# A change to a kernel

A Trainium2 kernel in raw Bass. Each change is traced through the code before it is run; then its result is given, and at the end why.

## The inputs

From the reference program:

~~~python
kernel_name = 'mk_flamingo_gated_d1_seqx_r8_1c1614'
~~~

The reference program's inputs, by name, type and shape:

~~~text
x: float32 [64, 128, 128]
ctx_512: float32 [64, 77, 64]
g_xattn: float32 [1]
g_ffn: float32 [1]
L0_xattn_Wq: float32 [128, 128]
L0_xattn_bq: float32 [128]
L0_xattn_Wk: float32 [64, 128]
L0_xattn_bk: float32 [128]
L0_xattn_Wv: float32 [64, 128]
L0_xattn_bv: float32 [128]
L0_xattn_Wo: float32 [128, 128]
L0_xattn_bo: float32 [128]
L0_ffn_Wg: float32 [128, 8]
L0_ffn_bg: float32 [8]
L0_ffn_W1: float32 [8, 128, 512]
L0_ffn_b1: float32 [8, 512]
L0_ffn_W2: float32 [8, 512, 128]
L0_ffn_b2: float32 [8, 128]
~~~

## The kernel

This version passes the check below. Parts that the changes do not touch are left out, as marked.

~~~python
from contextlib import ExitStack
import concourse.bass as bass
from concourse import mybir
F32 = mybir.dt.float32
F32R = mybir.dt.float32r
BF16 = mybir.dt.bfloat16
I32 = mybir.dt.int32
ALU = mybir.AluOpType
ACT = mybir.ActivationFunctionType
AX = mybir.AxisListType
HEADS = 16
DK = 8
EPS = 1e-5
HI = 64
LK = 78
def at(eng, sem, value):
    if not isinstance(value, int) or value > 0:
        eng.wait_ge(sem, value)
def flamingo(nc, x, ctx_in, g_xattn, g_ffn, Wq, bq, Wk, bk, Wv, bv, Wo, bo, Wg, bg, W1, b1, W2, b2, out):
    B, T, D = x.shape
    KV, DC = ctx_in.shape[1:]
    CB = 4
# ... lines 23 to 25 left out
    HALF = HEADS // 2
    RK = KV - HI
    RR = HALF * RK
    CH = 4
    PAIR = 2 * DK
    CT = 2 * PAIR
    SCALE = float(1.0 / (DK ** 0.5))
    E, _, F = W1.shape
    FC = F // 128
    TILE = 256
    SUB = TILE // 128
# ... lines 37 to 51 left out
    with es:
        routed = nc.dram_tensor("routed", (E * REGION + E * TILE, D + 1), F32, kind="Internal").ap()
        expert_out = nc.dram_tensor("expert_out", (2 * B * T + 2 * E * TILE, D), F32, kind="Internal").ap()
        def sb(name, shape, dt=F32):
            return es.enter_context(nc.sbuf_tensor(name, shape, dt))
        def ps(name, shape, dt=F32):
            return es.enter_context(nc.psum_tensor(name, shape, dt))
        def sem(name):
            return es.enter_context(nc.semaphore(name))
        ident = sb("ident", [128, 128])
        neg_ident = sb("neg_ident", [128, 128], F32R)
        restmask = sb("restmask", [RR, HALF * DK])
# ... lines 64 to 69 stand in the diff
        gate = sb("gate", [128, 2])
        xs = sb("xs", [T, B, D])
        arena = sb("arena", [128, E * (BUNDLE + F)])
        experts = arena[:, 0:E * BUNDLE].rearrange("p (e c) -> p e c", e=E)
# ... lines 74 to 81 stand in the diff
        qst = sb("qst", [D, 2, 2, T], F32R)
        mx = sb("mx", [T, 2, HALF], F32R)
        p = sb("p", [T, 2, HALF * KV])
        pt = sb("pt", [128, 2, (CH + 1) * T])
        oT = sb("oT", [128, 2 * T])
        rden = sb("rden", [T, HALF, 2])
# ... lines 88 to 102 left out
        before = sb("before", [T, T], BF16)
# ... lines 104 to 148 left out
            if len(dims) == 2:
                return view.rearrange("p (a b) -> p a b", b=dims[1])
            return view.rearrange("p (a b c) -> p a b c", b=dims[1], c=dims[2])
# ... lines 152 to 158 stand in the diff
        xg = part(late, O_XG, 2, SUB, D + 1)
        yb = part(late, O_YB, Y_DEEP, SUB, D)
        late_keys = km[:, :, :, :, :, :].rearrange("p u t b r k -> p (u t b r k)")
# ... lines 162 to 168 left out
        misc_ps = ps("misc_ps", [128, 512])
        turned_rows = pair_ps[:, 1, T:4 * T]
        count_ps = s_ps[:, 2, CH * LK + 8:CH * LK + 8 + (XB + 1) * E]
        last_count_ps = av_ps[:, 0:(XB + 1) * E]
        table_ps = [misc_ps[0:1, 2 * T + 16:2 * T + 16 + 2 * TILES], av_ps[0:1, T:T + 2 * TILES]]
        st_ps = s_ps[:, :, :].rearrange("p (v c) n -> p v c n", v=2)
        const_made = sem("const_made")
# ... lines 176 to 181 stand in the diff
        gates_done = sem("gates_done")
        wo_scaled = sem("wo_scaled")
# ... lines 184 to 198 stand in the diff
        proj_ps = sem("proj_ps")
        qh_done = sem("qh_done")
        q_done = sem("q_done")
# ... lines 202 to 209 left out
        av_done = sem("av_done")
# ... lines 211 to 261 left out
        FIRST = -CB
# ... lines 263 to 266 left out
        SPARE_BANK = 3
        ALL_CONSTS = 19
        SPLIT = 16
# ... lines 270 to 275 stand in the diff
            with eng.Fori(0, TURNS) as i:
                for u in range(XB):
                    step(i * XB + (START * XB + u), u, i + START)
            for k in range(B - XB, LATE):
                step(k, k % XB, k // XB)
        def has(k, lag):
            return not isinstance(k, int) or 0 <= k - lag < B
        def has_turn(k):
            return has(k, 0) or has(k, 3) or has(k, 5)
        def group(u, turn):
            return turn - 1 if u >= 5 else turn - 2
        def has_group(k, u):
            return not isinstance(k, int) or 0 <= group(u, k // XB) < B // XB
        def row_of(u, turn, lag):
            j = (u - lag) % XB
            g = turn - 2 if u >= lag - 2 * XB else turn - 3
# ... lines 292 to 294 left out
        def quad(k, u, turn):
            late_half = u // CB
            return turn * 2 + (1 + late_half), turn + late_half, u % CB
        def has_quad(k):
            return not isinstance(k, int) or 0 <= k // CB + 1 < QUADS
        def half_of(u, lag):
            b = (u - lag) % XB
            return (b // CB) % 2, b % CB
# ... lines 303 to 312 left out
        def has_tile(k, lag):
            return not isinstance(k, int) or 0 <= k - lag < TILES
        @block.sync
        def _(sp):
            def load_ctx(c, u):
                if c >= 2:
                    sp.wait_ge(ctxT_ps, c - 1)
                src = ctx_in[c * CB:(c + 1) * CB]
                sp.dma_start(ctx_rows[:, u, :, 0:DC], src.rearrange("b p d -> p b d")).then_inc(ctx_rows_in[u], 16)
            def load_x(n):
                at(sp, x_in, 16 * n)
                sp.dma_start(xs[:, n * XB:(n + 1) * XB, :],
                             x[n * XB:(n + 1) * XB].rearrange("b p d -> p b d")).then_inc(x_in, 16)
            def mask_keys(c, u):
                sp.wait_ge(k_done, c + 1)
                if c == 0:
                    sp.wait_ge(masks_made, 6)
                elif c == 1:
                    sp.wait_ge(cleared, 2)
                else:
                    sp.wait_ge(s_done, 8 * (c - 1))
                for h in range(HEADS // 2 if c == 0 else HEADS):
                    rows = slice(h * DK, (h + 1) * DK)
# ... lines 336 to 341 stand in the diff
                    sp.dma_start(place, W1.rearrange("e d f -> d e f")).then_inc(w1_in, 16)
                if part == 2:
                    for c in range(FC):
                        sp.dma_start(experts[:, :, O_W2 + c * D:O_W2 + (c + 1) * D],
                                     W2[:, c * 128:(c + 1) * 128, :].rearrange("e p d -> p e d")).then_inc(experts_in, 16)
                if part == 3:
                    with nc.allow_non_contiguous_dma("one bias per partition"):
                        for c in range(FC):
                            sp.dma_start(experts[:, :, O_B1 + c],
                                         b1[:, c * 128:(c + 1) * 128].rearrange("e p -> p e")).then_inc(experts_in, 16)
                    sp.dma_start(experts[:, :, O_B2:BUNDLE], b2.partition_broadcast(128)).then_inc(experts_in, 16)
# ... lines 353 to 355 left out
            for c in range(QUADS):
                if c % 2 == 0 and c // 2 + 1 < LOADS:
                    load_x(c // 2 + 1)
# ... lines 359 to 364 stand in the diff
                idx = tile_table[0:1, table, 0, i:i + 1] if isinstance(i, int) else tile_table[0:1, table, 0, bass.ds(i, 1)]
                row = sp.value_load(idx, min_val=0, max_val=E * REGION + (E - 1) * TILE)
                if not isinstance(i, int) or i >= 2:
                    sp.wait_ge(xgT_ps, i - 1)
                    sp.wait_ge(row_first_done, i - 1)
                sp.dma_start(xg[:, u], routed[bass.ds(row, TILE), :].rearrange("(p s) d -> p s d", s=SUB)).then_inc(xg_in[u], 16)
            def fill(row, n):
                rows = routed[bass.ds(row, TILE), :].rearrange("(p s) d -> p s d", s=SUB)
                sp.dma_start(rows[:, :, 0:D], empty[:, :, :]).then_inc(filled, 16)
                with nc.allow_non_contiguous_dma("one place per row"):
                    sp.dma_start(rows[:, :, D:D + 1], empty_label[:, n, :].bitcast(F32).unsqueeze(2)).then_inc(filled, 16)
            sp.wait_ge(const_made, ALL_CONSTS)
            for n in range(E):
                fill(E * REGION + n * TILE, E + n)
            sp.wait_ge(table_done, 1)
            for u in range(ROWS_DEEP):
                sp.wait_ge(scattered[u], 32 * EARLY_GROUPS)
            for i in range(EARLY):
                load_tile(0, i, i % 2)
                if 14 <= i < 14 + E:
                    e = i - 14
                    if e == 0:
                        sp.wait_ge(fill_known, 1)
                    fill(sp.value_load(fill_row[0:1, e:e + 1], min_val=0, max_val=E * REGION - TILE), e)
            sp.wait_ge(filled, 16 * 4 * E)
            sp.wait_ge(table_done, 2)
            for u in range(ROWS_DEEP):
                sp.wait_ge(scattered[u], 32 * (B // ROWS_DEEP))
            load_tile(1, EARLY, EARLY % 2)
            with sp.Fori(0, (TILES - EARLY - 1) // 2) as i:
                for u in range(2):
                    load_tile(1, i * 2 + (u + EARLY + 1), (u + EARLY + 1) % 2)
            for u in range(Y_DEEP):
                sp.wait_ge(y_out[u], 16 * SUB * ((TILES - 1 - u) // Y_DEEP + 1))
            def load_picked(c, u):
                if not isinstance(c, int):
                    sp.wait_ge(res_done, (c - (PICKS - 1)) * RB)
# ... lines 402 to 409 left out
        def _(pool):
# ... lines 411 to 423 left out
            nc.gpsimd.memset(v_rest[:, :, :, :, :], 0.0).then_inc(cleared, 1)
            nc.gpsimd.memset(km[:, 1, :, :, :, :].bitcast(F32), 0.0).then_inc(cleared, 1)
# ... lines 426 to 453 left out
            def step(k, u, turn):
                if has_norm(k):
                    pool.wait_ge(var_done, k + 2)
                    if isinstance(k, int) and k == -1:
                        pool.wait_ge(masks_made, 4)
# ... lines 459 to 461 left out
                if has_norm(k):
                    first = 0 if has(k, 4) else 1
                    last = 2 if has(k, -1) else 1
                    rows = xs[:, k - 4:k - 3, :] if last == 1 else (
# ... lines 466 to 475 left out
                    nc.gpsimd.tensor_tensor(xn[:, u % 2, first:last, :], centred[:, first:last, :],
                                            rstd[:, k + 1, first:last].unsqueeze(2).broadcast_to([T, last - first, D]),
                                            ALU.mult).then_inc(xn_done, 1)
# ... lines 479 to 483 left out
                if has(k, 21):
                    b = k - 21
                    _, _, d, _ = row_of(u, turn, 21)
# ... lines 487 to 494 left out
                if isinstance(k, int):
# ... lines 496 to 513 left out
                for u in range(Y_DEEP):
                    results(i * Y_DEEP + (LATE_STEPS + u), (LATE_STEPS + u) % Y_DEEP)
        @block.scalar
# ... lines 517 to 524 stand in the diff
            act.dma_start(gate[:, 0:1], g_xattn.partition_broadcast(128)).then_inc(gates_done, 16)
            act.dma_start(gate[:, 1:2], g_ffn.partition_broadcast(128)).then_inc(gates_done, 16)
            act.dma_start(wo[:, :], Wo).then_inc(gates_done, 16)
# ... lines 528 to 530 left out
            def first_masks():
                act.wait_ge(k_done, 1)
                act.wait_ge(masks_made, 6)
                for h in range(HEADS // 2, HEADS):
                    rows = slice(h * DK, (h + 1) * DK)
                    act.dma_start(km[rows, 0, :, :, h % CH, 0:KV].bitcast(F32).rearrange("p t j k -> p (t j) k"),
                                  kst[rows, 0, :, :].bitcast(F32).rearrange("p t (j k) -> p (t j) k", k=KV)
                                  ).then_inc(km_in[0], 16)
            def scale_projection():
# ... lines 540 to 542 left out
                nc.scalar.activation(wo[:, :], wo[:, :], ACT.Copy, scale=gate[:, 0:1]).then_inc(wo_scaled, 1)
                nc.scalar.activation(bo_rows[:, :], bo_rows[:, :], ACT.Copy, scale=gate[:, 0:1]).then_inc(bo_scaled, 1)
                act.wait_ge(const_made, 2)
                nc.scalar.activation(neg_ident[:, :], ident[:, :], ACT.Copy, scale=-1.0).then_inc(wo_scaled, 1)
            def step(k, u, turn):
                def exponentials(x):
                    b = k - 1
                    act.wait_ge(less_done, 2 * b + (x + 1))
                    at(act, ptB_ps, 2 * b + (x - 1))
                    scores = s_ps[:, 2 * x:2 * x + 2, 0:CH * LK].rearrange("q t (r k) -> q t r k", k=LK)
                    nc.scalar.activation(p[:, x, 0:HALF * HI].rearrange("q (t r k) -> q t r k", t=2, k=HI),
                                         scores[:, :, :, 0:HI], ACT.Exp, scale=SCALE)
                    nc.scalar.activation(p[:, x, HALF * HI:HALF * KV].rearrange("q (t r k) -> q t r k", t=2, k=RK),
                                         scores[:, :, :, HI:KV], ACT.Exp, scale=SCALE).then_inc(exp_done, 1)
                def turned(b, x):
                    act.wait_ge(ptA_ps, 2 * b + (x + 1))
                    at(act, av_done, 2 * b + (x - 1))
                    nc.scalar.activation(pt[:, x, 0:CH * T], pair_ps[:, 0, :], ACT.Copy).then_inc(ptA_sb, 1)
                if has_quad(k):
                    c, pair, phase = quad(k, u, turn)
# ... lines 563 to 582 stand in the diff
                if has_turn(k):
                    first = 0 if has(k, 0) else (1 if has(k, 3) else 2)
                    last = 3 if has(k, 5) else (2 if has(k, 3) else 1)
                    act.wait_ge(turn_ps, k + 1)
                    nc.scalar.activation(tT[:, first * T:last * T], turned_rows[:, first * T:last * T],
                                         ACT.Copy).then_inc(turn_sb, 1)
                if has(k, 1):
                    exponentials(0)
                if has(k, 2):
                    act.wait_ge(av_done, 2 * k - 2)
                    at(act, back_ps, k - 2)
                    nc.scalar.activation(oT[:, :], av_ps[:, 0:2 * T], ACT.Copy).then_inc(sums_sb, 1)
                if has(k, 0):
                    act.wait_ge(proj_ps, k + 1)
                    at(act, s_done, 2 * k - 2)
                    nc.scalar.activation(qst[:, u % 2, 0, :], misc_ps[:, 0:T], ACT.Identity,
# ... lines 599 to 602 left out
                if has_group(k, u) and u == 5:
                    g = group(u, turn)
                    act.wait_ge(route, g * ROUTE + 2)
                    nc.scalar.activation(probs[:, :, :], shifted[:, :, :], ACT.Exp).then_inc(gate_exp, 1)
                if has(k, 20):
                    g, j, d, uses = row_of(u, turn, 20)
                    act.wait_ge(route, g * ROUTE + 24)
                    at(act, scattered[d], uses * 32)
                    nc.scalar.activation(nrow[:, d, :, 0:D], xs[:, k - 20, :].unsqueeze(1).broadcast_to([T, 2, D]),
                                         ACT.Identity, bias=shift_now[:, j:j + 1],
# ... lines 613 to 618 stand in the diff
                    e = k - SPLIT
                    if e == 0:
                        act.wait_ge(w1_in, 32)
                    nc.scalar.activation(experts[:, e, 0:F].bitcast(F32R), experts[:, e, 0:F], ACT.Copy).then_inc(w1_high, 1)
            steps(act, step)
            def tile_step(k, u):
                if has_tile(k, 0):
# ... lines 626 to 628 left out
                    rows_ps = av_ps if isinstance(k, int) and k < SPARE_BANK else misc_ps
                    nc.scalar.activation(xgT[:, u, :], rows_ps[:, 0:TILE], ACT.Copy).then_inc(xgT_high, 1)
# ... lines 631 to 647 left out
        def _(dve):
            nc.vector.memset(ctx_rows[:, :, :, DC:DC + 1], 1.0).then_inc(masks_made, 1)
            nc.vector.memset(zero_eps[:, 0:1], 0.0).then_inc(masks_made, 1)
            nc.vector.memset(zero_eps[:, 1:2], EPS).then_inc(masks_made, 1)
            nc.vector.memset(half_power[:, :], -0.5).then_inc(masks_made, 1)
            nc.vector.memset(moments[:, :, :], 1.0).then_inc(masks_made, 1)
# ... lines 654 to 662 stand in the diff
                nc.vector.tensor_copy(
                    v_rest[:, :, :, :, :].rearrange("p u b x (c s d) -> p (u b x) c s d", s=2, d=PAIR)[:, :, :, 1],
                    restmask[:, :].rearrange("p (c d) -> p c d", d=PAIR).unsqueeze(1).broadcast_to(
                        [RR, 2 * CB * 2, CH, PAIR])).then_inc(masks_made, 1)
                nc.vector.memset(chosen[:, XB, :], 0.0).then_inc(masks_made, 1)
# ... lines 668 to 672 left out
            def early_table(n):
# ... lines 674 to 679 left out
                if n == 1:
                    link(nc.vector.tensor_scalar(tiles_i[:, :], tiles_i[:, :], TILE.bit_length() - 1, None,
                                                 ALU.arith_shift_right))
                    link(nc.vector.tensor_tensor(up_to[:, :, :], rank_e[:, :].unsqueeze(1).broadcast_to([T, E, E]),
                                                 rank_e[:, :].unsqueeze(2).broadcast_to([T, E, E]), ALU.is_ge))
                if n == 2:
                    link(nc.vector.tensor_copy(whole[:, :], tiles_i[:, :]))
                    link(nc.vector.tensor_tensor(up_to_tiles[:, :, :], up_to[:, :, :],
                                                 whole[:, :].unsqueeze(1).broadcast_to([T, E, E]), ALU.mult))
# ... lines 689 to 691 left out
                if n == 4:
                    link(nc.vector.scalar_tensor_tensor(out=early_first, in0=early_first, scalar=-float(TILE),
                                                        in1=region[:, :], op0=ALU.mult, op1=ALU.add))
# ... lines 695 to 707 left out
            def step(k, u, turn):
# ... lines 709 to 716 left out
                def turned(b, x):
                    dve.wait_ge(ptB_ps, 2 * b + (x + 1))
                    at(dve, av_done, 2 * b + (x - 1))
                    nc.vector.tensor_copy(pt[0:RR, x, CH * T:(CH + 1) * T], pair_ps[0:RR, 1, 0:T]).then_inc(ptB_sb, 1)
# ... lines 721 to 723 left out
                def routing_mid(g):
# ... lines 725 to 763 left out
                    if u == 3:
                        dve.wait_ge(route, first + 20)
                        nc.vector.tensor_tensor(onehot[:, :, :, :], onehot[:, :, :, :],
                                                place[:, :, :].unsqueeze(2).broadcast_to([T, XB, 2, E]),
                                                ALU.mult).then_inc(route, 1)
                    if u == 4:
                        at(dve, row_x, g * XB)
                        nc.vector.tensor_copy(scale_now[:, :], rstd[:, bass.ds(g * XB + 5, XB), 0]).then_inc(route, 1)
                        nc.vector.scalar_tensor_tensor(
                            out=shift_now[:, :], in0=mean_var[:, bass.ds(g * XB + 5, XB), 0, 0], scalar=-1.0,
                            in1=rstd[:, bass.ds(g * XB + 5, XB), 0], op0=ALU.mult, op1=ALU.mult).then_inc(route, 1)
                def routing_end(g):
                    first = g * ROUTE
                    if u == 6:
                        dve.wait_ge(route, first + 4)
                        nc.vector.tensor_tensor(probs[:, :, :], probs[:, :, :], over_experts(group_stat[:, :]),
                                                ALU.mult).then_inc(route, 1)
                    if u == 7:
                        dve.wait_ge(route, first + 7)
                        nc.vector.tensor_tensor(onehot[:, :, 0, :], onehot[:, :, 0, :], ranks, ALU.mult).then_inc(route, 1)
                    if u == 0:
                        dve.wait_ge(route, first + 10)
                        nc.vector.scalar_tensor_tensor(out=probs[:, :, :], in0=onehot[:, :, 0, :], scalar=-2.0,
                                                       in1=probs[:, :, :], op0=ALU.mult, op1=ALU.add).then_inc(route, 1)
                    if u == 1:
                        dve.wait_ge(route, first + 13)
                        nc.vector.tensor_tensor(onehot[:, :, 1, :], onehot[:, :, 1, :], ranks, ALU.mult).then_inc(route, 1)
                    if u == 2:
                        dve.wait_ge(route, first + 16)
                        at(dve, count_done, g)
# ... lines 794 to 799 left out
                    if u == 4:
                        dve.wait_ge(route, first + 22)
                        at(dve, row_label, g * XB)
                        nc.vector.tensor_copy(labels[:, :, :, 1], slot_f[:, :, :]).then_inc(route, 1)
                        nc.vector.tensor_copy(labels[:, :, :, 0], result_row[:, bass.ds(g * XB, XB), :]).then_inc(route, 1)
                def places(g):
# ... lines 806 to 809 left out
                    nc.vector.tensor_tensor(place[:, :, :], now_ps[:, 0:XB * E].rearrange("p (b e) -> p b e", e=E),
                                            base[:, :].unsqueeze(1).broadcast_to([T, XB, E]), ALU.add).then_inc(route, 1)
# ... lines 812 to 814 left out
                def keys_values():
                    if has_quad(k):
                        c, _, phase = quad(k, u, turn)
                        buf = 1 - u // CB
                        if phase == 1:
                            dve.wait_ge(kh_done, c + 1)
# ... lines 821 to 838 stand in the diff
                    if has(k, -1):
                        dve.wait_ge(stats1_done, k + 2)
# ... lines 841 to 846 left out
                    if has_norm(k):
# ... lines 848 to 851 left out
                        if isinstance(k, int) and k == -1:
                            dve.wait_ge(masks_made, 4)
                        nc.vector.sem_inc(dve_passed)
                        nc.vector.tensor_tensor(mean_var[:, k + 1, :, :], moments[:, :, :],
                                                zero_eps[:, :].unsqueeze(1).broadcast_to([T, 2, 2]), ALU.add).then_inc(var_done, 1)
                def first_stats():
                    if has(k, -2):
                        if u == XB - 2:
                            dve.wait_ge(x_in, turn * 16 + 32)
# ... lines 861 to 868 left out
                if has_group(k, u) and u == 3:
                    places(group(u, turn))
# ... lines 871 to 888 left out
                if has(k, 3):
# ... lines 890 to 892 left out
                    nc.vector.tensor_tensor(xs[:, b, :], misc_ps[:, T:2 * T], xs[:, b, :], ALU.add).then_inc(x2_done, 1)
                if has(k, 5):
# ... lines 895 to 898 left out
                    if has_group(k, u) and u == 5:
                        dve.wait_ge(route, group(u, turn) * ROUTE + 2)
# ... lines 901 to 905 left out
                if has(k, 2):
                    b = k - 2
                    back = av_ps[:, 2 * T:4 * T].rearrange("p (j s h d) -> p j s h d", j=HALF, s=2, d=DK)
# ... lines 909 to 911 left out
                    at(dve, turn_ps, k)
                    nc.vector.tensor_tensor(
                        cc[:, u % 2, :].rearrange("p (j h d) -> p j h d", j=HALF, d=DK), back[:, :, 0],
                        rden[:, :, :].unsqueeze(3).broadcast_to([T, HALF, 2, DK]), ALU.mult).then_inc(cc_done, 1)
# ... lines 916 to 925 left out
                if has_group(k, u):
                    routing_end(group(u, turn))
                if has(k, 20):
                    g, j, d, uses = row_of(u, turn, 20)
                    dve.wait_ge(route, g * ROUTE + ROUTE)
                    at(dve, scattered[d], uses * 32)
# ... lines 932 to 934 left out
                if SPLIT < k <= SPLIT + E:
                    e = k - SPLIT - 1
# ... lines 937 to 954 stand in the diff
                late = cum[:, E:2 * E]
                late_first = first_row[:, E:2 * E]
# ... lines 957 to 966 left out
                if t == 8:
                    link(nc.vector.tensor_tensor(tiles_f[:, :], tiles_f[:, :], whole[:, :], ALU.subtract))
                    link(nc.vector.tensor_tensor(up_to_tiles[:, :, :], up_to[:, :, :],
                                                 tiles_f[:, :].unsqueeze(1).broadcast_to([T, E, E]), ALU.mult))
                if t == 9:
                    link(nc.vector.tensor_reduce(late, up_to_tiles[:, :, :], AX.X, ALU.add))
                    link(nc.vector.tensor_scalar(late, late, cum[:, E - 1:E], None, ALU.add))
                if t == 10:
                    link(nc.vector.tensor_tensor(late_first, late, tiles_f[:, :], ALU.subtract))
                    link(nc.vector.scalar_tensor_tensor(out=late_first, in0=late_first, scalar=-float(TILE),
                                                        in1=rest_first[:, :], op0=ALU.mult, op1=ALU.add))
# ... lines 978 to 981 left out
                if t == 12:
                    link(nc.vector.tensor_tensor(reached_by[:, :], reached[:, :], row_step[:, :], ALU.mult))
                    link(nc.vector.tensor_reduce(tile_f[:, 0:1], reached_by[:, :], AX.X, ALU.add))
                    link(nc.vector.tensor_tensor(tile_f[:, 0:1], tile_f[:, 0:1], tile_rows[:, :], ALU.add))
                if t == 13:
                    link(nc.vector.tensor_tensor(reached_by[:, :], reached[:, :], expert_step[:, :], ALU.mult))
# ... lines 988 to 1002 left out
            dve.wait_ge(av_done, 2 * B)
            dve.wait_ge(experts_in, 16 * (1 + 2 * FC))
            dve.wait_ge(w1_split, E)
            def tile_step(k, u):
# ... lines 1007 to 1020 left out
                if has_tile(k, 2):
# ... lines 1022 to 1030 left out
                    nc.vector.tensor_tensor(yb[:, w], pair_ps[:, v, 0:TILE].rearrange("p (s d) -> p s d", s=SUB),
                                            wbuf[:, v, O_B2:BUNDLE].unsqueeze(1).broadcast_to([128, SUB, D]), ALU.add).then_inc(y_done, 1)
# ... lines 1033 to 1040 left out
                if isinstance(k, int):
                    late_table(k - 3)
            tile_steps(dve, step, tile_step, Y_DEEP)
            with dve.Fori(0, B // RB // PICKS) as i:
                for u in range(PICKS):
                    c = i * PICKS + u
                    dve.wait_ge(picked_in[u], i * 16 + 16)
                    for w in range(2):
                        done = res_chain if w == 0 else res_done
                        for j in range(RB):
# ... lines 1051 to 1053 left out
                            nc.vector.scalar_tensor_tensor(
                                out=xs[:, b, :], in0=picked[:, u, j, w * D:(w + 1) * D], scalar=weight[:, b, w:w + 1],
                                in1=xs[:, b, :], op0=ALU.mult, op1=ALU.add).then_inc(done, 1)
        @block.tensor
        def _(pe):
# ... lines 1059 to 1065 left out
            def quad_read(k, u, turn):
                c, _, phase = quad(k, u, turn)
                if phase == 0:
                    pe.wait_ge(ctxT_sb, c + 1)
                if phase == 1:
# ... lines 1071 to 1079 stand in the diff
                    last = nc.tensor.transpose(table_ps[n][:, a * TILES:(a + 1) * TILES], tile_f[0:TILES, a:a + 1],
                                               ident[0:TILES, 0:TILES])
                return last
            def step(k, u, turn):
                def scores():
# ... lines 1085 to 1088 left out
                    pe.wait_ge(km_in[half], (turn if u == 0 else turn + 1) * KM_IN)
                    at(pe, exp_done, 2 * b)
                    if has_group(k, u) and u == 3:
                        counts(group(u, turn))
                    for n, (qpart, kpart) in enumerate(((0, 0), (1, 0), (0, 1))):
                        for t in range(4):
                            rows = slice(32 * t, 32 * t + 32)
                            last = nc.tensor.matmul(s_ps[:, t, 0:CH * LK], qst[rows, v, qpart, :],
                                                    km[rows, half, kpart, j].rearrange("p r k -> p (r k)"),
# ... lines 1098 to 1100 left out
                def counts(g, now_ps=count_ps):
# ... lines 1102 to 1104 left out
                    for j in range(XB):
                        last = nc.tensor.matmul(now_ps[:, (j + 1) * E:], ones[:, :],
                                                chosen[:, j, :].unsqueeze(1).broadcast_to([T, XB - j, E]),
                                                start=False, stop=True, skip_group_check=True)
                    last.then_inc(count_done, 1)
                def less_maxima(x):
                    b = k - 1
                    pe.wait_ge(max_done, 2 * b + (x + 1))
                    if isinstance(b, int) and b == 0:
                        pe.wait_ge(wo_scaled, 2)
                    for t in range(2):
                        last = nc.tensor.matmul(
                            s_ps[:, 2 * x + t, 0:CH * LK], neg_ident[:, :],
                            mx[:, x, t * CH:(t + 1) * CH].unsqueeze(2).broadcast_to([T, CH, LK]),
                            start=False, stop=True, skip_group_check=True)
                    last.then_inc(less_done, 1)
                def turn_weights(b, x):
                    pe.wait_ge(exp_done, 2 * b + (x + 1))
                    at(pe, ptA_sb, 2 * b + x)
                    for c in range(CH):
# ... lines 1125 to 1127 left out
                    at(pe, ptB_sb, 2 * b + x)
                    nc.tensor.transpose(pair_ps[0:RR, 1, 0:T], p[:, x, 4 * T:4 * T + RR], ident[:, :]).then_inc(ptB_ps, 1)
                def weighted(x):
                    b = k - 2
# ... lines 1132 to 1144 stand in the diff
                    c, pair, phase = quad(k, u, turn)
                    buf = 1 - u // CB
                    if not isinstance(k, int) or k >= 1:
                        projections_read(k - 1)
                    elif k > FIRST:
                        quad_read(k - 1, (u - 1) % XB, -1)
                    if phase == 0:
                        pe.wait_ge(ctx_rows_in[buf], pair * 16 + 16)
                        for j in range(CB):
                            last = nc.tensor.transpose(misc_ps[0:DC + 1, j * KV:(j + 1) * KV], ctx_rows[:, buf, j, :],
                                                       ident[0:KV, 0:KV])
                        last.then_inc(ctxT_ps, 1)
                    if phase == 1:
                        if isinstance(k, int) and k < 0:
# ... lines 1159 to 1178 stand in the diff
                    pe.wait_ge(exp_done, 2 * B)
                    counts(group(u, turn), last_count_ps if k >= B + XB else count_ps)
                if has(k, 2):
# ... lines 1182 to 1200 left out
                if has_turn(k):
                    if has_quad(k):
                        quad_read(k, u, turn)
# ... lines 1204 to 1206 left out
                    if isinstance(k, int) and k == TURN_TABLE + 1:
                        pe.wait_ge(table_done, 1)
                    if has(k, 0):
                        if isinstance(k, int) and k == 0:
# ... lines 1211 to 1232 left out
            pe.wait_ge(masks_made, 1)
            steps(pe, step)
            def tile_step(k, u):
                if has_tile(k, 0):
                    pe.wait_ge(xg_in[u], (k // 2) * 16 + 16 if isinstance(k, int) else (k - u) * 8 + 16)
# ... lines 1238 to 1302 left out
~~~

## The check

Each version is built for the chip and then run in the instruction-level simulator with its race detector on. The run must end, and the outputs must be finite and agree with the reference within bounds. A version can fail by a data race, a semaphore race, a deadlock, NaN or inf, wrong values, a read of memory that it has not written, or a refusal by the build. The simulator fills memory that was never written with NaN and refuses most reads of bytes that still belong to an earlier tile.

## Change 1, to the kernel above

~~~diff
--- before.py
+++ after.py
@@ -64,6 +64,7 @@
         wq = sb("wq", [D, D])
         bq_col = sb("bq_col", [D, 1])
         wk = sb("wk", [DC + 1, D])
+        wv_in = sb("wv_in", [DC + 1, D])
         wv = sb("wv", [DC + 1, D])
         wo = sb("wo", [D, D])
         bo_rows = sb("bo_rows", [T, D])
@@ -74,8 +75,7 @@
         w1_low = arena[:, E * BUNDLE:E * (BUNDLE + F)]
         ctx_rows = sb("ctx_rows", [KV, 2, CB, DC + 1])
         ctxT = sb("ctxT", [DC + 1, CB * KV])
-        ctx_pairs = sb("ctx_pairs", [DC + 1, CB, 2 * HI])
-        ctx_rest = sb("ctx_rest", [DC + 1, CB, RR])
+        v_rows = sb("v_rows", [KV, CB, 2, 2, CT])
         kst = sb("kst", [128, 2, 2, CB * KV], F32R)
         km = sb("km", [128, 2, 2, CB, CH, LK], F32R)
         v_rest = sb("v_rest", [RR, 2, CB, 2, 128])
@@ -152,7 +152,7 @@
         O_XG = max(2 * BUNDLE + 2 * FC * TILE, PICKS * RB * 2 * D)
         O_YB = O_XG + 2 * SUB * (D + 1)
         late = sb("late", [128, O_YB + Y_DEEP * SUB * D])
-        v_pairs = late[:, 0:2 * CB * HALF * CT].rearrange("p (u b j c) -> p u b j c", u=2, b=CB, j=HALF)
+        v_pairs = late[:, 0:2 * CB * HALF * CT].rearrange("p (u b x s c) -> p u b x s c", u=2, b=CB, x=2, s=4)
         wbuf = part(late, 0, 2, BUNDLE)
         hT = part(late, 2 * BUNDLE, 2, FC, TILE)
         picked = part(late, 0, PICKS, RB, 2 * D)
@@ -176,6 +176,7 @@
         masks_made = sem("masks_made")
         cleared = sem("cleared")
         kv_weights_in = sem("kv_weights_in")
+        wv_done = sem("wv_done")
         q_weights_in = sem("q_weights_in")
         x_in = sem("x_in")
         ctx_rows_in = [sem(f"ctx_rows_in{u}") for u in range(2)]
@@ -184,15 +185,13 @@
         bo_scaled = sem("bo_scaled")
         ctxT_ps = sem("ctxT_ps")
         ctxT_sb = sem("ctxT_sb")
-        copies_done = sem("copies_done")
         k_ps = sem("k_ps")
         kh_done = sem("kh_done")
         k_done = sem("k_done")
-        v_pairs_ps = sem("v_pairs_ps")
+        v_ps = sem("v_ps")
         v_even_done = sem("v_even_done")
-        v_odd_done = sem("v_odd_done")
-        v_rest_ps = sem("v_rest_ps")
-        v_rest_done = sem("v_rest_done")
+        v_rows_done = sem("v_rows_done")
+        v_in = [sem(f"v_in{u}") for u in range(2)]
         km_in = [sem(f"km_in{u}") for u in range(2)]
         turn_ps = sem("turn_ps")
         turn_sb = sem("turn_sb")
@@ -270,6 +269,7 @@
         START = 4
         TURNS = B // XB - 1 - START
         KM_IN = 16 * HEADS
+        V_IN = 16 * (HALF + 1)
         def steps(eng, step):
             for k in range(FIRST, START * XB):
                 step(k, k % XB, k // XB)
@@ -336,6 +336,20 @@
                     sp.dma_start(km[rows, u, :, :, h % CH, 0:KV].bitcast(F32).rearrange("p t j k -> p (t j) k"),
                                  kst[rows, u, :, :].bitcast(F32).rearrange("p t (j k) -> p (t j) k", k=KV)
                                  ).then_inc(km_in[u], 16)
+            def place_values(c, u):
+                sp.wait_ge(v_rows_done, c + 1)
+                if c == 0:
+                    sp.wait_ge(masks_made, 9)
+                    sp.wait_ge(cleared, 1)
+                if c >= 2:
+                    sp.wait_ge(av_done, 8 * c - 8)
+                sp.dma_start(v_pairs[HI:128, u, :, :, 1].rearrange("p b x c -> p (b x) c"),
+                             v_rows[0:HI, :, :, 1].rearrange("p b x c -> p (b x) c")).then_inc(v_in[u], 16)
+                blocks = v_rest[:, u].rearrange("p b x (c s d) -> p (b x) c s d", s=4, d=DK)
+                heads = v_rows[HI:KV].rearrange("p b x s (c d) -> p (b x) s c d", c=CH)
+                for h in range(HALF):
+                    with nc.allow_non_contiguous_dma("the values of one head"):
+                        sp.dma_start(blocks[h * RK:(h + 1) * RK, :, h // 2, h % 2, :], heads[:, :, h % 2, h // 2, :]).then_inc(v_in[u], 16)
             def load_experts(part):
                 if part < 2:
                     place = experts[:, :, 0:F] if part == 0 else w1_low.rearrange("p (e f) -> p e f", e=E)
@@ -359,6 +373,7 @@
                 if c + 2 < QUADS:
                     load_ctx(c + 2, c % 2)
                 mask_keys(c, c % 2)
+                place_values(c, c % 2)
                 if c in (2, 3, 5, 7):
                     load_experts((2, 3, 5, 7).index(c))
             def load_tile(table, i, u):
@@ -517,8 +532,8 @@
         def _(act):
             act.dma_start(wk[0:DC, :], Wk).then_inc(kv_weights_in, 16)
             act.dma_start(wk[DC:DC + 1, :], bk.rearrange("(a n) -> a n", a=1)).then_inc(kv_weights_in, 16)
-            act.dma_start(wv[0:DC, :], Wv).then_inc(kv_weights_in, 16)
-            act.dma_start(wv[DC:DC + 1, :], bv.rearrange("(a n) -> a n", a=1)).then_inc(kv_weights_in, 16)
+            act.dma_start(wv_in[0:DC, :], Wv).then_inc(kv_weights_in, 16)
+            act.dma_start(wv_in[DC:DC + 1, :], bv.rearrange("(a n) -> a n", a=1)).then_inc(kv_weights_in, 16)
             act.dma_start(wq[:, :], Wq).then_inc(q_weights_in, 16)
             with nc.allow_non_contiguous_dma("one bias per partition"):
                 act.dma_start(bq_col[:, :], bq.rearrange("(p a) -> p a", a=1)).then_inc(q_weights_in, 16)
@@ -563,20 +578,20 @@
                     buf = 1 - u // CB
                     if phase == 0:
                         act.wait_ge(ctxT_ps, c + 1)
-                        at(act, copies_done, 2 * c)
+                        at(act, v_ps, c)
                         nc.scalar.activation(ctxT[:, :], misc_ps[0:DC + 1, 0:CB * KV], ACT.Copy).then_inc(ctxT_sb, 1)
                     if phase == 1:
                         act.wait_ge(k_ps, c + 1)
                         at(act, km_in[buf], pair * KM_IN)
                         nc.scalar.activation(kst[:, buf, 0, :], misc_ps[:, 0:CB * KV], ACT.Copy).then_inc(kh_done, 1)
                     if phase == 2:
-                        act.wait_ge(v_pairs_ps, c + 1)
+                        act.wait_ge(v_ps, c + 1)
                         if isinstance(c, int) and c == 0:
                             act.wait_ge(masks_made, 9)
                         at(act, av_done, 8 * c - 8)
                         nc.scalar.activation(
-                            v_pairs[0:HI, buf].rearrange("p b j c -> p (b j) c")[:, :, 0:DK],
-                            misc_ps[0:HI, :].rearrange("p (j c) -> p j c", c=2 * DK)[:, :, 0:DK],
+                            v_pairs[0:HI, buf, :, :, 0].rearrange("p b x c -> p (b x) c"),
+                            misc_ps[0:HI, :].rearrange("p (a s c) -> p a s c", s=2, c=CT)[:, :, 0],
                             ACT.Copy).then_inc(v_even_done, 1)
                 if has(k, 2):
                     turned(k - 2, 1)
@@ -613,6 +628,11 @@
                                          scale=scale_now[:, j:j + 1]).then_inc(row_x, 1)
                 if isinstance(k, int) and k == -3:
                     first_masks()
+                if isinstance(k, int) and k == FIRST:
+                    act.wait_ge(kv_weights_in, 64)
+                    nc.scalar.activation(
+                        wv[:, :].rearrange("p (x s c d) -> p x s c d", x=2, s=2, d=DK),
+                        wv_in[:, :].rearrange("p (x c s d) -> p x s c d", x=2, s=2, d=DK), ACT.Copy).then_inc(wv_done, 1)
                 if isinstance(k, int) and k == -1:
                     scale_projection()
                 if isinstance(k, int) and SPLIT <= k < SPLIT + E:
@@ -654,9 +674,9 @@
             nc.vector.memset(km[:, 0, :, :, :, :].bitcast(F32), 0.0).then_inc(masks_made, 1)
             nc.vector.memset(v_pairs[:, :, :, :, :], 0.0).then_inc(masks_made, 1)
             dve.wait_ge(masks_made, 7)
-            pairs = v_pairs.rearrange("p u b j c -> p (u b j) c")
-            nc.vector.memset(pairs[0:HI, :, PAIR:PAIR + DK], 1.0).then_inc(masks_made, 1)
-            nc.vector.memset(pairs[HI:128, :, PAIR + DK:CT], 1.0).then_inc(masks_made, 1)
+            pairs = v_pairs.rearrange("p u b x s c -> p (u b x) s c")
+            nc.vector.memset(pairs[0:HI, :, 2], 1.0).then_inc(masks_made, 1)
+            nc.vector.memset(pairs[HI:128, :, 3], 1.0).then_inc(masks_made, 1)
             def rest_masks():
                 dve.wait_ge(const_made, 5)
                 dve.wait_ge(cleared, 1)
@@ -821,18 +841,11 @@
                             nc.vector.tensor_tensor(kst[:, buf, 1, :], misc_ps[:, 0:CB * KV], kst[:, buf, 0, :].bitcast(F32),
                                                     ALU.subtract).then_inc(k_done, 1)
                         if phase == 2:
-                            dve.wait_ge(v_pairs_ps, c + 1)
-                            at(dve, av_done, 8 * c - 8)
-                            nc.vector.tensor_copy(
-                                v_pairs[HI:128, buf].rearrange("p b j c -> p (b j) c")[:, :, DK:2 * DK],
-                                misc_ps[HI:128, :].rearrange("p (j c) -> p j c", c=2 * DK)[:, :, DK:2 * DK]).then_inc(v_odd_done, 1)
-                        if phase == 3:
-                            dve.wait_ge(v_rest_ps, c + 1)
-                            nc.vector.tensor_tensor(
-                                v_rest[:, buf].rearrange("p b x (c s d) -> p (b x) c s d", s=2, d=PAIR)[:, :, :, 0],
-                                misc_ps[0:RR, :].rearrange("p (a c d) -> p a c d", c=CH, d=PAIR),
-                                restmask[:, :].rearrange("p (c d) -> p c d", d=PAIR).unsqueeze(1).broadcast_to(
-                                    [RR, 2 * CB, CH, PAIR]), ALU.mult).then_inc(v_rest_done, 1)
+                            dve.wait_ge(v_ps, c + 1)
+                            if c >= 1:
+                                dve.wait_ge(v_in[(c - 1) % 2], ((c - 1) // 2 + 1) * V_IN)
+                            nc.vector.tensor_copy(v_rows[:, :, :, :, :].rearrange("p b x s c -> p (b x s c)"),
+                                                  misc_ps[0:KV, :]).then_inc(v_rows_done, 1)
                 def norms():
                     if has_norm(k):
                         at(dve, var_done, k + 1)
@@ -937,18 +950,6 @@
                     dve.wait_ge(w1_high, e + 1)
                     low = w1_low[:, e * F:(e + 1) * F]
                     nc.vector.tensor_tensor(low.bitcast(F32R), low, experts[:, e, 0:F], ALU.subtract).then_inc(w1_split, 1)
-                if has_quad(k):
-                    c, _, phase = quad(k, u, turn)
-                    if phase == 0:
-                        dve.wait_ge(ctxT_sb, c + 1)
-                        at(dve, v_rest_ps, c)
-                        rows = ctxT[:, :].rearrange("p (b k) -> p b k", b=CB)
-                        nc.vector.tensor_copy(
-                            ctx_pairs[:, :, :].rearrange("p b (i k) -> p b i k", i=2),
-                            rows[:, :, 0:HI].unsqueeze(2).broadcast_to([DC + 1, CB, 2, HI])).then_inc(copies_done, 1)
-                        nc.vector.tensor_copy(
-                            ctx_rest[:, :, :].rearrange("p b (h k) -> p b h k", h=HALF),
-                            rows[:, :, HI:KV].unsqueeze(2).broadcast_to([DC + 1, CB, HALF, RK])).then_inc(copies_done, 1)
             for k in range(FIRST, LATE):
                 step(k, k % XB, k // XB)
             def late_table(t):
@@ -1071,9 +1072,7 @@
                     pe.wait_ge(k_done, c + 1)
                 if phase == 2:
                     pe.wait_ge(v_even_done, c + 1)
-                    pe.wait_ge(v_odd_done, c + 1)
-                if phase == 3:
-                    pe.wait_ge(v_rest_done, c + 1)
+                    pe.wait_ge(v_rows_done, c + 1)
             def turn_table(n):
                 pe.wait_ge(tile_columns, n + 1)
                 for a in range(2):
@@ -1132,13 +1131,14 @@
                     buf, j = half_of(u, 2)
                     if x == 0:
                         at(pe, cc_done, b)
+                        pe.wait_ge(v_in[buf], (turn if u < 2 else turn + 1) * V_IN)
                     pe.wait_ge(ptA_sb, 2 * b + (x + 1))
                     pe.wait_ge(ptB_sb, 2 * b + (x + 1))
                     nc.tensor.matmul(av_ps[:, x * T:(x + 1) * T], v_rest[:, buf, j, x, :], pt[0:RR, x, 4 * T:5 * T],
                                      start=True, stop=False, skip_group_check=True)
                     for c in range(CH):
                         last = nc.tensor.matmul(av_ps[c * CT:(c + 1) * CT, x * T:(x + 1) * T],
-                                                v_pairs[:, buf, j, x * CH + c, :], pt[:, x, c * T:(c + 1) * T],
+                                                v_pairs[:, buf, j, x, :, c * DK:(c + 1) * DK], pt[:, x, c * T:(c + 1) * T],
                                                 start=False, stop=True, skip_group_check=True)
                     last.then_inc(av_done, 1)
                 if has_quad(k):
@@ -1159,20 +1159,12 @@
                             pe.wait_ge(kv_weights_in, 64)
                         nc.tensor.matmul(misc_ps[:, 0:CB * KV], wk[:, :], ctxT[:, :], start=True, stop=True).then_inc(k_ps, 1)
                     if phase == 2:
-                        pe.wait_ge(copies_done, 2 * c + 2)
+                        if isinstance(k, int) and k < 0:
+                            pe.wait_ge(wv_done, 1)
                         for j in range(CB):
-                            last = nc.tensor.matmul(
-                                misc_ps[:, j * D:(j + 1) * D],
-                                ctx_pairs[:, j, :], wv[:, :],
-                                start=True, stop=True)
-                        last.then_inc(v_pairs_ps, 1)
-                    if phase == 3:
-                        for j in range(CB):
-                            last = nc.tensor.matmul(
-                                misc_ps[0:RR, j * D:(j + 1) * D],
-                                ctx_rest[:, j, :], wv[:, :],
-                                start=True, stop=True)
-                        last.then_inc(v_rest_ps, 1)
+                            last = nc.tensor.matmul(misc_ps[0:KV, j * D:(j + 1) * D], ctxT[:, j * KV:(j + 1) * KV],
+                                                    wv[:, :], start=True, stop=True)
+                        last.then_inc(v_ps, 1)
                 if has(k, 1):
                     scores()
                 elif has_group(k, u) and u == 3:
~~~

### Trace

1. Hunks in order.
- `wv_in` is added ([DC+1, D]). `ctx_pairs` and `ctx_rest` go, and `v_rows` [KV, 4, 2, 2, 32] comes.
- `v_pairs` is viewed as u b x s c.
- Semaphores: `wv_done`, `v_ps`, `v_rows_done` and `v_in[2]` come. `copies_done`, `v_pairs_ps`, `v_odd_done`, `v_rest_ps` and `v_rest_done` go. `V_IN = 16*9`.
- sync: `place_values(c, c % 2)` runs after `mask_keys`, with nine DMAs from `v_rows` into `v_pairs` and `v_rest`.
- act: Wv and bv land in `wv_in`. The `ctxT` overwrite waits `v_ps`. Phase 2 copies slice s=0. At k=FIRST it permutes `wv_in` into `wv`.
- dve: the ones memsets are re-indexed. Phase 2 copies `misc_ps[0:KV]` to `v_rows`. Phase 3 and the ctx copies go.
- pe: `quad_read` waits change, `weighted` waits `v_in` and takes a strided stationary operand, phase 2 is four matmuls, and phase 3 is empty.

2. Column layout. D = 128 = x2 · c4 · s2 · d8, with head = 8x + 2c + s. The permute writes x s c d, so V in `misc_ps` and `v_rows` is [b, x, s, (c d)], 4·2·2·32 = 512 columns, one bank. ACT views it "p (a s c)" with a = 8 = (b x) and takes s=0, the even heads, into `v_pairs[0:HI, buf, :, :, 0]`. Both sides are [64, 8, 32]. The DMA takes s=1 into rows 64:128, slot 1. The stationary slice `[:, buf, j, x, :, c*DK:(c+1)*DK]` is [128, 4, 8]: even values, odd values, low ones, high ones. The old order was values in 0:16, ones for 0:HI in 16:24 and ones for HI:128 in 24:32. It is the same order.

3. `v_rest`. The old product put values in columns 0:16 of each 32, masked by head, and the mask in 16:32. The new block `[h*RK:(h+1)*RK, :, h // 2, h % 2, :]` is rows of head h, c = h//2, s = h%2. The source is `heads[:, :, h % 2, h // 2, :]`, the same head. Everything off the blocks must be zero. `memset(v_rest..., 0.0).then_inc(cleared, 1)` on gpsimd supplies it, and sync waits `cleared` 1 at c=0. The mask columns 16:32 are written by the DVE copy in `rest_masks`, disjoint from the DMA's bytes. PE waits `ptB_sb`, a DVE increment far later than that copy, before reading `v_rest`. The values agree.

4. `v_in` values. Per quad: 1 + 8 DMAs of 16 = 144 = V_IN. For k=2 (u=2, turn=0): b=0, half 0, wait 1·144 on `v_in[0]`. For k=9 (u=1, turn=1): b=7, half 1, wait 1·144. For k=10: b=8, half 0, wait 288, quad 2's. The next use of a buffer is gated by `av_done >= 8*c - 8`: for c=2, 8, which is batches 0 to 3 with two halves each. Increments of the next quad therefore cannot meet the present wait. Individual DMAs may finish in any order, but each wait takes the full sum, as the Trainium skill's DMA page requires.

5. Can `v_rows` be overwritten while a DMA reads it? DVE at c waits `v_in[(c-1) % 2] >= ((c-1)//2+1)*V_IN`: c=1 waits 144 on 0, c=2 waits 144 on 1, c=3 waits 288 on 0. All nine DMAs of c-1 have finished by then. `c` is a Python int on DVE, since its loop is `for k in range(FIRST, LATE)`, so the list index and `if c >= 1` are legal. Sync also uses a Python range.

6. Is there a cycle? DVE at k=4c-2 waits for `place_values(c-1)`, which needs `av_done` 8(c-2), produced at PE step k=4(c-2)+1 = 4c-7. That is earlier. Sync reaches it after `load_ctx(c+1)`, needing `ctxT_ps` c, produced at k=4(c-2), and after `mask_keys(c-1)`, needing `s_done` 8(c-2), also earlier. `load_ctx(c+2)` is issued before `place_values(c)`. `mask_keys(c+1)` follows `place_values(c)`, whose `v_rows_done` c+1 comes at k=4c-2, while the keys are wanted at k=4c+5. First trips: k=-4 ACT copies `ctxT`, then waits `kv_weights_in` 64 (its own four DMAs, already issued). PE needs `wv_done` at k=-2. No cycle is seen.

7. `ctxT` reuse: its readers are now only the K and V matmuls. `at(act, v_ps, c)` follows the V matmul of quad c-1, and PE runs K before V. `misc_ps` reuse: `quad_read` phase 2 waits `v_even_done` and `v_rows_done` before PE's next use. Phase 3 produces nothing, so the missing wait there goes with its block.

8. PSUM banks. ACT reads `misc_ps[0:HI]` and DVE now reads `misc_ps[0:KV]`, both released by `v_ps`. The old pair was split at partition 64. The Trainium skill's PSUM page says ScalarE-read with VectorE-read on one bank × quadrant also collides on the chip. Does a wait order them? DVE waits `v_in` of c-1 and ACT waits `av_done`; neither orders the other, and at c=0 both start on `v_ps`. On silicon this is a real hazard. The check's detector concerns conflicting accesses; two reads leave the bytes unchanged, and whether it reports read against read is not settled by the lines. This stays an open risk.

9. Operand legality. The permute on ACT reads x, s, c, d with steps 64, 8, 16, 1: four free dims that cannot merge. The destination is contiguous. The skill's SBUF page speaks of a 4-D tensor layout for an operand, with partitions carried apart, so four free dims fit that statement. The other ACT operands printed use at most three, and the skill does not state a narrower limit for ACTIVATE. The `v_pairs` memset keeps five index slots on a six-dim view. The omitted last dim is whole and the region is one contiguous run of 2048, so it can collapse. The stationary [128, 4, 8] has two free dims. The new DMAs have partition plus two dims, partition leading, and the eight per-head ones are inside `allow_non_contiguous_dma`. Neither the permute nor the memset is refuted, though the permute is a moderate risk.

10. First-write checks. `wv_in` is filled by the four-DMA wait at 64. `wv` is fully written by the permute before `wv_done`. `v_rows` is fully written, 512 columns on KV partitions, before any DMA. For `v_pairs`, sync waits `masks_made` 9 at c=0: ctx_rows 1, zero_eps 2 and 3, half_power 4, moments 5, km 6, v_pairs 7, ones 8 and 9. ACT waits the same 9. Space: +512 + 2048 bytes against removed 2048 and `ctx_rest`, so it shrinks.

11. Later aliasing. `late` is reused by `wbuf` after `av_done` 2B on DVE. PE took `v_in` before those matmuls, so the placement DMAs are finished by then.

12. Weighing. Layout, counts, reuse and progress all close. The riskiest new access is the DMA read of `v_rows` against the next DVE overwrite, closed by `dve.wait_ge(v_in[(c - 1) % 2], ...)`. Two risks remain: a refusal of the four-dim ACT operand, and a reported read-read collision in `misc_ps`. Neither is established by the printed lines, so the forecast is a pass with reserve.

Verdict before the run: it passes the check (chance of passing: 64 in 100).

### Result

The version was refused by the build.

~~~text
AssertionError: matmul: the stationary operand (lhsT) lowers to [[6924, 128], [32, 4], [1, 8]], which must be a [K, M] pattern with exactly one free dimension (got 3 dims including the partition dim); slice or rearrange lhsT so its free dims merge (the compiler back end: "RHS AP can only have one free dimension")
  line 1226, in _: steps(pe, step)
  line 275, in steps: step(k, k % XB, k // XB)
  line 1175, in step: weighted(0)
  line 1140, in weighted: last = nc.tensor.matmul(av_ps[c * CT:(c + 1) * CT, x * T:(x + 1) * T],
~~~

## Trying a fix

The build refuses the `v_pairs` matmul in `weighted`. Its stationary operand lowers to 128 partitions and then two free dims, [32, 4] and [1, 8]: four slots s at step 32, and eight values d at step 1. Eight steps of 1 end at 8, not 32, so they cannot merge, and one free dimension is demanded. Step 9 counted both dims without objecting. The changed operand line sets it off; the `wv` permutation made s, c, d the storage order.

A repair needs 32 evenly spaced columns in the order s, d. Storing s, d, c gives position 32s + 4d + c, hence step 4 for each c. Permuting `wv` keeps the `v_pairs` copies in whole runs of 32. The `v_rest` source, however, needs c, d order, so the rows from `HI` are turned back in `v_rows`.

~~~diff
--- before.py
+++ after.py
@@ -632,6 +632,6 @@
                     act.wait_ge(kv_weights_in, 64)
                     nc.scalar.activation(
-                        wv[:, :].rearrange("p (x s c d) -> p x s c d", x=2, s=2, d=DK),
-                        wv_in[:, :].rearrange("p (x c s d) -> p x s c d", x=2, s=2, d=DK), ACT.Copy).then_inc(wv_done, 1)
+                        wv[:, :].rearrange("p (x e c) -> p x e c", x=2, c=CH),
+                        wv_in[:, :].rearrange("p (x c e) -> p x e c", x=2, e=PAIR), ACT.Copy).then_inc(wv_done, 1)
                 if isinstance(k, int) and k == -1:
                     scale_projection()
@@ -845,6 +845,10 @@
                             if c >= 1:
                                 dve.wait_ge(v_in[(c - 1) % 2], ((c - 1) // 2 + 1) * V_IN)
-                            nc.vector.tensor_copy(v_rows[:, :, :, :, :].rearrange("p b x s c -> p (b x s c)"),
-                                                  misc_ps[0:KV, :]).then_inc(v_rows_done, 1)
+                            nc.vector.tensor_copy(v_rows[0:HI].rearrange("p b x s c -> p (b x s c)"),
+                                                  misc_ps[0:HI, :])
+                            nc.vector.tensor_copy(
+                                v_rows[HI:KV].rearrange("p b x s c -> p (b x s c)").rearrange(
+                                    "p (a c d) -> p a c d", c=CH, d=DK),
+                                misc_ps[HI:KV, :].rearrange("p (a d c) -> p a c d", c=CH, d=DK)).then_inc(v_rows_done, 1)
                 def norms():
                     if has_norm(k):
@@ -1139,5 +1143,6 @@
                     for c in range(CH):
                         last = nc.tensor.matmul(av_ps[c * CT:(c + 1) * CT, x * T:(x + 1) * T],
-                                                v_pairs[:, buf, j, x, :, c * DK:(c + 1) * DK], pt[:, x, c * T:(c + 1) * T],
+                                                v_pairs[:, buf, j, x].rearrange("p s c -> p (s c)").rearrange(
+                                                    "p (e c) -> p e c", c=CH)[:, :, c], pt[:, x, c * T:(c + 1) * T],
                                                 start=False, stop=True, skip_group_check=True)
                     last.then_inc(av_done, 1)
~~~

The operand becomes one free dim of 32 columns at step 4, with even values, odd values and both sets of ones in their old order. The permutation falls to three free dims, which removes one risk of step 9. Counts and space stay; `v_rows_done` rises on the second DVE copy, as `exp_done` rises on the second of two activations. Remaining risks are a fault hidden behind the build error, above all the reads of `misc_ps` in step 8. Chance of passing: 77 in 100.

The patched version failed with a data race.

~~~text
PsumBankConflict: PSUM bank conflict (core 0): Activation READ(misc_ps) and the earlier DVE READ(misc_ps) both use PSUM bank 7, partitions 0-31, and nothing orders them: the earlier instruction is DVE instruction #12 and engine Activation is only synchronized with DVE instructions through #10. Two engines may not access one 2048-byte PSUM bank within the same 32-partition quadrant at the same time, reads included and whether or not their bytes overlap (here partitions 0-63 on DVE and 0-63 on Activation): the bank is one single-ported RAM per partition and the hardware does not arbitrate. On trn2 the NEFF runs to completion and NRT reports TRAINIUM_NC_ERROR_TYPE_PSUM_COLLISION (NRT_EXEC_COMPLETED_WITH_ERR, code 1004), a colliding read can return corrupted data and a colliding Activation or DVE write is mostly dropped; measured for every pairing of a PE write, an Activation read or write and a DVE read or write in one block, clean across quadrants and across banks. Order the two with a semaphore wait, or put them on different banks. (neuron-cc's scheduler fences such pairs, in a pass c
~~~

### A second try, on top of the first

The first fault is gone: the build accepted the operand and the simulator ran. A second fault, which the build error hid, now shows; it is the hazard of step 8. The message, cut at its end, names an Activation read of `misc_ps` after DVE instruction #12, a read on partitions 0-63 of bank 7, while Activation is synchronized with DVE only through #10.

Phase 2 fits: ACT reads `misc_ps[0:HI]` and the first DVE copy reads the same 64 partitions, both after `v_ps`. Change 1 caused it by widening the old DVE read of `HI:128` to begin at 0. A repair must order the two reads: DVE waits for `v_even_done`, as phase 1 makes DVE wait for `kh_done`. PE already waits for both reads before it reuses the bank.

~~~diff
--- before.py
+++ after.py
@@ -843,4 +843,5 @@
                         if phase == 2:
                             dve.wait_ge(v_ps, c + 1)
+                            dve.wait_ge(v_even_done, c + 1)
                             if c >= 1:
                                 dve.wait_ge(v_in[(c - 1) % 2], ((c - 1) // 2 + 1) * V_IN)
~~~

With the wait, the ACT read ends before either DVE copy begins, and `quad_read` still waits for both before the next write of `misc_ps`. The new wait closes no visible cycle: ACT's `av_done` 8c - 8 comes from PE step 4c - 3, before step 4c - 2 in which DVE waits, and `masks_made` 9 comes from the start. What remains is a fault past this point, in the placement DMAs or in lines left out. Chance of passing: 77 in 100.

The patched version passed the check.

The last run confirms the one-dimension operand and that waiting for `v_even_done` removes the reported conflict; the patched version was not run on a chip. The wait cures the read overlap. The second try's "must order the two reads" is too strict: the message also allows the two reads to be put on different banks. The wait also holds back more than the fault needs: the second DVE copy, on `HI:KV`, shares no 32-partition quadrant with ACT's read of `0:HI`, yet also waits. Issuing that copy before the new wait would free it from that wait, provided that the `v_ps` and `v_in` waits come ahead of it and that `v_rows_done` moves to the copy of `0:HI`, which is then the last. No run tested the three-dim permute alone.

## Why change 1 failed

The build's message states the first rule: a matmul's stationary operand has exactly one free dimension. The earlier `v_pairs[:, buf, j, x * CH + c, :]` was a run of adjacent columns, which protected this matmul.

The second rule is in the Trainium skill's PSUM page and in the simulator's message: ScalarE and VectorE may not read one bank within the same quadrant at the same time. A shared producer such as `v_ps` releases both readers but orders neither. Before the change, ACT read `0:HI` and DVE read `HI:128`, in different quadrants, so no wait between them was needed.

The trace in hindsight. Step 9 went wrong. It reached the deciding operand and closed it without any rule for a stationary operand. The 4-D layout from the SBUF page, which the step cites for ACT, is the general layout of an operand and does not lift the narrower limit on the weights. The other printed stationary operands, such as `qst[rows, v, qpart, :]`, `neg_ident[:, :]` and `wk[:, :]`, each have one free dim; the printed broadcast patterns with two appear as moving operands.

Step 2's order was right, but same order is not same access pattern.

Step 8 was right about the two reads and called them a real hazard on silicon. It left open whether the check reports read against read; the run after the first try shows that it does. Step 12 then carried the hazard as a mere reserve in a forecast of a pass, although step 8 had found no wait that orders the pair. Its list of two remaining risks also leaves out the stationary operand that the build refused.

Step 9's doubt about the four-dim permute was not decided by either message: the first try cut the permute to three free dims before any simulation, and the patched version keeps that form.

To carry over. When a change re-slices the operand that a matmul loads as weights, write out its steps and counts and check that the free dims merge into one (outer step = inner count × inner step), even if the elements come in the right order. When it widens or moves a PSUM access, check by bank and quadrant which accesses of another engine, reads included, it can now meet with nothing to order them; order such a pair or put the two on different banks or quadrants.
